# A change to a kernel

A Trainium2 kernel in Tile. Each change is traced through the code before it is run; then its result is given, and at the end why.

## The inputs

From the reference program:

~~~python
kernel_name = 'mk_hybrid_d1_jaxref_r4_0a2a10'
~~~

The reference program's inputs, by name, type and shape:

~~~text
L0_attn_a_x: float32 [4, 1024, 256]
L0_attn_a_W_in: float32 [3, 256, 256]
L0_attn_a_b_in: float32 [3, 256]
L0_attn_a_params_log: float32 [3, 256]
L0_attn_a_W_mid: float32 [2, 256, 256]
L0_attn_a_b_mid: float32 [2, 256]
L0_attn_a_w1_w: float32 [256, 256]
L0_attn_a_w1_b: float32 [256]
L0_attn_a_w2_w: float32 [256, 256]
L0_attn_a_w2_b: float32 [256]
L0_attn_a_ln_g: float32 [256]
L0_attn_a_ln_b: float32 [256]
L0_attn_b_Wq: float32 [512, 256]
L0_attn_b_Wkv_down: float32 [64, 256]
L0_attn_b_Wk_up: float32 [512, 64]
L0_attn_b_Wv_up: float32 [512, 64]
L0_attn_b_Wo: float32 [256, 512]
L0_ffn_weight: float32 [256, 256]
L0_ffn_bias: float32 [256]
L0_ffn_so_conv_w: float32 [64, 4]
L0_ffn_so_conv_b: float32 [64]
L0_ffn_so_gamma: float32 [64]
L0_ffn_so_beta: float32 [64]
L0_ffn_so_lin_w: float32 [256, 64]
L0_ffn_so_lin_b: float32 [256]
L0_ffn_si_conv_w: float32 [64, 4]
L0_ffn_si_conv_b: float32 [64]
L0_ffn_si_gamma: float32 [64]
L0_ffn_si_beta: float32 [64]
L0_ffn_si_lin_w: float32 [256, 64]
L0_ffn_si_lin_b: float32 [256]
~~~

## The kernel

This version passes the check below. Parts that the changes do not touch are left out, as marked.

~~~python
import math
from contextlib import ExitStack, nullcontext
from itertools import chain
import concourse.bass as bass
import concourse.tile as tile
from concourse import mybir
from concourse._compat import with_exitstack
from concourse.masks import make_identity
F32 = mybir.dt.float32
I32 = mybir.dt.int32
F32R = mybir.dt.float32r
BF16 = mybir.dt.bfloat16
# ... lines 13 to 17 left out
P = 128
B = 4
T = 1024
D = 256
KD = D // P
TPB = T // P
NT = B * TPB
NBLK = B * T // 512
HEADS = 8
HD = 64
PAIRS = HEADS // 2
TOPK = 32
EPS = 1e-5
V_BIN = 0
V_PAR = 6
V_BMID = 12
# ... lines 34 to 39 left out
NV = 27
# ... lines 41 to 56 left out
def exp_exact(nc, pool, x, n, tag):
    def new(s, dt=F32):
        return pool.tile([P, n], dt, tag=f"{tag}_{s}", name=f"{tag}_{s}")
    xc, k, f, q, p2, out = new("x"), new("k"), new("f"), new("q"), new("p", I32), new("o")
    nc.vector.tensor_scalar(xc, x, -87.0, 88.0, ALU.max, ALU.min)
    nc.vector.tensor_scalar(k, xc, 1.0 / math.log(2.0), 12582912.0, ALU.mult, ALU.add)
    nc.vector.tensor_scalar(k, k, 12582912.0, None, ALU.subtract)
    nc.vector.scalar_tensor_tensor(f, k, -0.693359375, xc, ALU.mult, ALU.add)
    nc.vector.scalar_tensor_tensor(f, k, 2.12194440054690583e-4, f, ALU.mult, ALU.add)
    nc.vector.tensor_scalar(q, f, 1.0 / math.factorial(7), None, ALU.mult)
    for i in range(6, 0, -1):
        nc.vector.scalar_tensor_tensor(q, q, 1.0 / math.factorial(i), f, ALU.add, ALU.mult)
    nc.vector.tensor_scalar(p2, k, 127.0, 8388608.0, ALU.add, ALU.mult)
    nc.vector.scalar_tensor_tensor(out, q, 1.0, p2.bitcast(F32), ALU.add, ALU.mult)
    return out
def cos_sin(nc, pool, theta, n):
# ... lines 73 to 75 left out
    nc.vector.tensor_scalar(k, theta, 1.0 / (2.0 * math.pi), 12582912.0, ALU.mult, ALU.add)
    nc.vector.tensor_scalar(k, k, 12582912.0, None, ALU.subtract)
# ... lines 78 to 80 left out
    nc.vector.scalar_tensor_tensor(z, k, -c1, theta, ALU.mult, ALU.add)
    nc.vector.scalar_tensor_tensor(z, k, -c2, z, ALU.mult, ALU.add)
    nc.vector.scalar_tensor_tensor(z, k, -c3, z, ALU.mult, ALU.add)
# ... lines 84 to 86 left out
    for i in (9, 7, 5, 3):
        sign = 1.0 if i % 4 == 1 else -1.0
        nc.vector.scalar_tensor_tensor(s, s, sign / math.factorial(i), z2, ALU.add, ALU.mult)
    nc.vector.scalar_tensor_tensor(s, s, 1.0, z, ALU.add, ALU.mult)
    nc.vector.tensor_scalar(c, z2, 1.0 / math.factorial(12), None, ALU.mult)
    for i in (10, 8, 6, 4, 2):
        sign = 1.0 if i % 4 == 0 else -1.0
        nc.vector.scalar_tensor_tensor(c, c, sign / math.factorial(i), z2, ALU.add, ALU.mult)
    nc.vector.tensor_scalar(c, c, 1.0, None, ALU.add)
    for _ in range(2):
        nc.vector.scalar_tensor_tensor(t, s, -2.0, s, ALU.mult, ALU.mult)
        nc.vector.scalar_tensor_tensor(s, s, 2.0, c, ALU.mult, ALU.mult)
        last = nc.vector.tensor_scalar(c, t, 1.0, None, ALU.add).ins
    return c, s, last
def layer_norm(nc, pool, tag, views, rstd=None, shift=None):
# ... lines 102 to 106 left out
    for i, v in enumerate(views):
        st = pool.tile([P, 6], F32, tag=f"{tag}_st", name=f"{tag}_st", bufs=4)
        nc.vector.bn_stats(st, v)
        nc.vector.bn_aggr(mv[:, i, :], st)
    rsqrt(nc, pool, tag, mv[:, :, 1], rstd)
    nc.vector.scalar_tensor_tensor(shift, mv[:, :, 0], -1.0, rstd, ALU.mult, ALU.mult)
    return rstd, shift
def normalized_t(nc, pool, psum, tag, ptag, views, rstd, shift, ident):
    pt = psum.tile([P, KD, len(views) * P], ptag, "pt")
    for i in range(len(views)):
        xn = pool.tile([P, D], F32, tag="fx_xn", name="xn", bufs=2)
        nc.scalar.activation(xn, views[i], AF.Identity, bias=shift[:, i : i + 1], scale=rstd[:, i : i + 1])
        for k in range(KD):
            nc.tensor.transpose(pt[:, k, i * P : (i + 1) * P], xn[:, k * P : (k + 1) * P], ident)
    return pt
def warm(nc, pool, func):
    t = pool.tile([P, 1], F32, tag="warm", name="warm")
    nc.gpsimd.memset(t, 0.0)
    nc.scalar.activation(t, t, func)
def split(nc, hi, lo, src):
    last = nc.scalar.copy(hi, src).ins
    nc.vector.tensor_tensor(lo, src, hi.bitcast(F32), ALU.subtract)
    return last
def products(nc, dst, pairs, start=True, stop=True):
# ... lines 131 to 141 stand in the diff
        nc = self.nc = tc.nc
        self.ident, self.vecs, self.brow, self.psum = ident, vecs, brow, psum
        cp = ctx.enter_context(tc.tile_pool(name="lru_c", bufs=1))
        self.sp = ctx.enter_context(tc.tile_pool(name="lru_s", bufs=2))
        self.wp = ctx.enter_context(tc.tile_pool(name="lru_w", bufs=1))
# ... lines 147 to 194 stand in the diff
                else:
# ... lines 196 to 210 stand in the diff
        rstd, shift = layer_norm(nc, self.sp, "lx", xs)
        for j in range(2):
            r = slice(2 * j, 2 * j + 2)
            pt = normalized_t(nc, self.sp, self.psum, "lx", "pt", xs[r], rstd[:, r], shift[:, r], self.ident)
            last = split(nc, *(v[:, :, j * 256 : (j + 1) * 256] for v in xnt), pt)
# ... lines 216 to 245 stand in the diff
        nc.vector.tensor_tensor(hi, ui, cc, ALU.mult)
# ... lines 247 to 268 stand in the diff
        n = len(tiles) * P
        ot, zt = bufs or self.buffers()
# ... lines 271 to 281 stand in the diff
            for k in range(KD):
                nc.tensor.matmul(
                    pz, w[:, k, 2, c * P : (c + 1) * P], ot[:, k, :], start=(k == 0), stop=(k == KD - 1)
                )
            last_gelu = nc.scalar.activation(zt[:, c, :], pz, AF.Gelu, bias=vecs[:, V_B1 + c : V_B1 + c + 1])
        self.last_gelu = last_gelu.ins
        yield
        for c in range(KD):
            pz = self.psum.tile([P, 512], tag, "pz2")[:, 0:n]
            for k in range(KD):
                nc.tensor.matmul(
                    pz, w[:, k, 3, c * P : (c + 1) * P], zt[:, k, :], start=(k == 0), stop=(k == KD - 1)
                )
            nc.vector.scalar_tensor_tensor(
                ot[:, c, :], pz, vecs[:, V_B2 + c : V_B2 + c + 1], ot[:, c, :], ALU.add, ALU.add
            )
        yield
        pys = []
        for j in range(len(tiles) // 2):
            py = self.psum.tile([P, 2, D], "pu" if tag == "pu" else "py", "py")
            for i in range(2):
                tk = slice((2 * j + i) * P, (2 * j + i + 1) * P)
                for k in range(KD):
                    nc.tensor.transpose(py[:, i, k * P : (k + 1) * P], ot[:, k, tk], self.ident)
            pys += [py[:, 0, :], py[:, 1, :]]
        rstd, shift = layer_norm(nc, sp, f"ly{len(tiles)}", pys)
        gain, base = self.brow[:, 0, :], self.brow[:, 1, :]
        for q, tile_q in enumerate(tiles):
            xt = xs[tile_q]
            yn = sp.tile([P, D], F32, tag="yn", name="yn", bufs=3)
            if last:
                nc.gpsimd.tensor_tensor(xt, xt, base, ALU.add)
            self.last_yn = nc.scalar.activation(
                yn, pys[q], AF.Identity, bias=shift[:, q : q + 1], scale=rstd[:, q : q + 1]
            ).ins
            if last:
                engine = nc.vector if bufs else nc.gpsimd
                engine.tensor_tensor(yn, yn, gain, ALU.mult)
                engine.tensor_tensor(xt, xt, yn, ALU.add)
            else:
                nc.gpsimd.tensor_tensor(yn, yn, gain, ALU.mult)
                nc.gpsimd.tensor_tensor(yn, yn, base, ALU.add)
                nc.gpsimd.tensor_tensor(xt, xt, yn, ALU.add)
        yield
class Ffn:
    def __init__(self, tag, tc, bp, x, w):
# ... lines 328 to 331 left out
        self.bst = bp.tile([P, NBLK + 1, 6], F32, tag="bst", name=f"bst_{tag}", bufs=2)
        self.counted = 0
        self.dram, self.turned, self.full = None, {}, {}
    def head(self, blk, sp, psum, ptag, pairs=(0, 1), xtag="fx", ttag="ft"):
        nc, w = self.nc, self.w
        if blk not in self.norm:
            self.norm[blk] = self.bp.tile([P, 2, 4], F32, tag=f"norm{blk}", name=f"norm{blk}_{self.tag}")
            self.xc[blk] = self.bp.tile([P, 512], F32, tag=f"xc{blk}", name=f"xc{blk}_{self.tag}")
        norm = self.norm[blk]
        tiles = slice(2 * pairs[0], 2 * pairs[-1] + 2)
        tokens = slice(256 * pairs[0], 256 * pairs[-1] + 256)
        n = 256 * len(pairs)
        layer_norm(
            nc, sp, f"fx{len(pairs)}", self.x[blk * 4 : blk * 4 + 4][tiles], norm[:, 0, tiles], norm[:, 1, tiles]
        )
        yield
        tt = sp.tile([P, KD, 512], F32, tag=ttag, name="ft", bufs=1 if ttag == "ft" else 2)[:, :, 0:n]
        for i, j in enumerate(pairs):
            r = slice(2 * j, 2 * j + 2)
            xs = self.x[blk * 4 + 2 * j : blk * 4 + 2 * j + 2]
            pt = normalized_t(nc, sp, psum, xtag, ptag, xs, norm[:, 0, r], norm[:, 1, r], w.ident)
            nc.scalar.copy(tt[:, :, i * 256 : (i + 1) * 256], pt)
            yield
        if self.dram:
            if blk not in self.turned:
                self.turned[blk] = self.dram.tile([P, KD, 512], F32, tag=f"tt{blk}", name=f"tt{blk}")
            nc.sync.dma_start(self.turned[blk][:, :, tokens], tt)
        pc = psum.tile([P, 512], ptag, "pc")[:, 0:n]
        for k in range(KD):
            nc.tensor.matmul(pc[k * 64 : (k + 1) * 64, :], w.cw[:, k, :], tt[:, k, :], start=True, stop=True)
        c = self.xc[blk][:, tokens]
        self.convolved = nc.scalar.activation(c, pc, AF.Identity, bias=w.vecs[:, V_CB : V_CB + 1]).ins
        nc.vector.bn_stats(self.bst[:, self.counted, :], c)
        self.counted += 1
        yield
# ... lines 367 to 383 left out
    def load(self, blk, sp, tag="ta"):
# ... lines 385 to 392 left out
    def ahead(self, blk, sp, psum, tag):
        nc = self.nc
        tt = self.load(blk, sp)
        self.full[blk] = self.dram.tile([P, 4, D], F32, tag=f"pf{blk}", name=f"pf{blk}")
        for j in range(2):
            pf = psum.tile([P, 2, D], tag, "pfa")
# ... lines 399 to 406 left out
        return self.nc.scalar.activation(x, x, AF.Gelu, bias=self.bt, scale=self.bs).ins
    def tile(self, i, sp, psum, tags, out=None, fast=False, parts=None, tt=None):
# ... lines 409 to 411 left out
        blk, tk = i // 4, slice((i % 4) * P, (i % 4 + 1) * P)
        full = None
        if blk in self.full:
            full = sp.tile([P, D], F32, tag="full", name="full")
            nc.sync.dma_start(full, self.full[blk][:, i % 4, :])
        pl = psum.tile([P, 2, D], tags[0], "pl")
        self.logits_product(pl, i)
# ... lines 419 to 425 left out
        for s in range(2):
            self.ordered(nc.vector.max, m8[:, s, 0, :], pl[:, s, :])
        nc.gpsimd.tensor_scalar(nm, m8[:, :, 0, 0], -1.0, 0.0, ALU.mult, ALU.add)
        for s in range(2):
            nc.scalar.activation(
                ex[:, s, :], pl[:, s, :], AF.Exp, bias=nm[:, s : s + 1], accum_out=ssum[:, s : s + 1]
            )
            self.last_exp = nc.scalar.activation(e8[:, s, :], m8[:, s, 0, :], AF.Exp, bias=nm[:, s : s + 1]).ins
# ... lines 434 to 440 left out
        pool.tensor_tensor(ex, ex, wk, ALU.subtract)
# ... lines 442 to 445 left out
        norm = self.norm[blk]
        if full is not None:
            nc.vector.scalar_tensor_tensor(full, full, rs[:, 0:1], ex[:, 0, :], ALU.mult, ALU.mult)
            ob = full
        else:
            if tt is not None:
                pf = psum.tile([P, D], tags[2], "pf")
                self.full_product(pf, tt, q)
            else:
                xn = sp.tile([P, D], F32, tag="fxn", name="fxn")
                with self.tc.issue_after(self.convolved):
                    nc.scalar.activation(
                        xn, x, AF.Identity, bias=norm[:, 1, q : q + 1], scale=norm[:, 0, q : q + 1]
                    )
                pf = self.product(sp, psum, tags, xn, None, parts)
            ob = sp.tile([P, D], F32, tag="ob", name="ob")
            nc.scalar.mul(ob, pf, rs[:, 0:1])
            pool.tensor_tensor(ob, ob, ex[:, 0, :], ALU.mult)
        yield
        xg = sp.tile([P, D], F32, tag="xg", name="xg", bufs=2)
        sc = sp.tile([P, 2], F32, tag="sc", name="sc")
        pool.tensor_scalar(sc, norm[:, :, q], rs[:, 1:2], 0.0, ALU.mult, ALU.add)
        nc.scalar.activation(xg, x, AF.Identity, bias=sc[:, 1:2], scale=sc[:, 0:1])
        pool.tensor_tensor(xg, xg, ex[:, 1, :], ALU.mult)
        nc.gpsimd.tensor_tensor(x, x, ob, ALU.add)
        pi = self.product(sp, psum, tags, xg, w.bias, parts)
        if out is None or fast:
            nc.vector.tensor_tensor(x, x, pi, ALU.add)
        else:
            yi = sp.tile([P, D], F32, tag="yi", name="yi")
# ... lines 476 to 482 stand in the diff
            ins = make(*args).ins
        self.last_topk = ins if self.keep else None
    def product(self, sp, psum, tags, v, bias, parts):
        nc, w = self.nc, self.w
        px = psum.tile([P, KD, P], tags[1], "px")
        for k in range(KD):
            nc.tensor.transpose(px[:, k, :], v[:, k * P : (k + 1) * P], w.ident)
        dst = psum.tile([P, D], tags[2], "pf")
        if bias is not None:
            nc.tensor.matmul(dst, w.ones, bias, start=True, stop=False)
        if parts:
            vt = [sp.tile([P, KD, P], F32R, tag=f"vt{i}", name=f"vt{i}", bufs=1) for i in range(2)]
            split(nc, *vt, px)
            products(
                nc,
                dst,
                [([t[:, k, :] for t in vt], [t[:, k, :] for t in parts]) for k in range(KD)],
                start=bias is None,
            )
            return dst
        vt = sp.tile([P, KD, P], F32, tag="vt", name="vt", bufs=2)
        nc.scalar.copy(vt, px)
        for k in range(KD):
            nc.tensor.matmul(
                dst, vt[:, k, :], w.wf[:, k, :], start=(k == 0 and bias is None), stop=(k == KD - 1)
            )
        return dst
def attn_weights(nc, pool, psum, tag, w_attn, w_down, wqk, wvo, wd):
# ... lines 511 to 517 left out
    def halves(parts, src):
        nc.scalar.copy(parts[0], src)
        nc.gpsimd.tensor_tensor(parts[1], src, parts[0].bitcast(F32), ALU.subtract)
    halves(wd, t)
    for k in range(KD):
        pm = psum.tile([P, 512], tag, "pmw")
        for h in range(HEADS):
            nc.tensor.matmul(
                pm[:, h * HD : (h + 1) * HD],
# ... lines 527 to 532 left out
        nc.scalar.mul(t, pm, HD**-0.5)
        halves([v[:, k, :] for v in wqk], t)
        yield
    for g in range(0, PAIRS, 2):
        pm = psum.tile([P, 2, D], tag, "pmw")
        for j in range(4):
            h = 2 * g + j
            nc.tensor.matmul(
                pm[j % 2 * HD : (j % 2 + 1) * HD, j // 2, :],
# ... lines 542 to 550 left out
QB = 256
QT = QB // P
class Attention:
    def __init__(self, tc, x, ident, ident64, wqk, wvo, wd, sp, wp):
        self.nc, self.x, self.ident, self.ident64 = tc.nc, x, ident, ident64
        self.wqk, self.wvo, self.wd, self.sp, self.wp = wqk, wvo, wd, sp, wp
        self.hp = None
        self.k, self.xnt, self.qs, self.on = {}, {}, {}, {}
    def prepare(self, b, nb, psum, tag, groups=((0, 1), (2, 3)), whole=True):
        nc, sp, wp = self.nc, self.sp, self.wp
        xs = self.x[b * TPB + 4 * nb : b * TPB + 4 * nb + 4]
        xnt = self.xnt[b, nb] = [
            wp.tile([P, KD, 512], F32R, tag=f"xnt{nb}{part}", name=f"xnt{nb}{part}") for part in range(2)
        ]
        if nb == 0:
            self.k[b] = (
                wp.tile([P, T], F32R, tag="kh", name="kh", bufs=2),
                wp.tile([P, T], F32R, tag="kl", name="kl", bufs=2),
                wp.tile([P, TPB, HD], F32, tag="la", name="la", bufs=2),
            )
        for group in groups:
# ... lines 572 to 575 left out
            sl = slice(group[0] * P, (group[-1] + 1) * P)
# ... lines 577 to 583 left out
    def latents(self, b, nb, sl, psum, tag):
        nc = self.nc
        kh, kl, _ = self.k[b]
        xnt = [t[:, :, sl] for t in self.xnt[b, nb]]
        n = sl.stop - sl.start
        to = slice(nb * 512 + sl.start, nb * 512 + sl.stop)
        pm = psum.tile([P, 512], tag, "pml")[:, 0:n]
# ... lines 591 to 593 left out
        nc, (kh, kl, la) = self.nc, self.k[b]
# ... lines 595 to 601 left out
    def queries(self, b, nb, g, psum, tag):
        nc, xnt = self.nc, self.xnt[b, nb]
        qs = self.qs[b, nb, g] = self.wp.tile([P, 2, 512], F32R, tag="qs", name="qs", bufs=2)
        pm = psum.tile([P, 512], tag, "pmq")
# ... lines 606 to 613 left out
    def heads(self, b, psum):
        nc, sp, wp = self.nc, self.sp, self.hp
        kh, kl, la = self.k[b]
        pending = []
        for nb, g, qb in ((nb, g, qb) for nb in range(2) for g in range(PAIRS) for qb in range(512 // QB)):
            if g == 0:
                self.on[b, nb, qb] = [
                    wp.tile([P, PAIRS, QB], F32R, tag=f"on{qb}{part}", name=f"on{qb}{part}") for part in range(2)
# ... lines 622 to 624 left out
            for q2 in range(QT):
                tk = slice(qb * QB + q2 * P, qb * QB + (q2 + 1) * P)
                for j in range(2):
                    sc = psum.tile([P, T], "sc", "sc")
                    for i, kk in enumerate((kh, kl)):
                        for kb in range(2):
                            sl = slice(kb * 512, (kb + 1) * 512)
# ... lines 632 to 640 left out
                    for half in range(2):
# ... lines 642 to 645 left out
                        dst = pts[j][:, 4 * half : 4 * half + 4, q2 * P : (q2 + 1) * P]
# ... lines 647 to 655 left out
    def values_sum(self, pts, on, la, psum):
        nc = self.nc
        po = psum.tile([P, QB], "s", "pmo")
# ... lines 659 to 668 left out
    def output(self, b, nb, psum, tiles=range(4)):
# ... lines 670 to 697 left out
def run(*gens):
    for g in gens:
        for _ in g:
            pass
class Weights:
    pass
def ffn_weights(nc, rp, cp, w, lint, lin_t, w_ffn, rows):
    vecs = w.vecs
    grp = cp.tile([P, 32], F32, tag="grp", name="grp")
# ... lines 707 to 713 left out
    for s in range(2):
        for k in range(KD):
            nc.gpsimd.tensor_scalar(
                w.cw[:, k, s * 32 : (s + 1) * 32],
                grp,
                vecs[:, V_CW + 2 * s + k : V_CW + 2 * s + k + 1],
                0.0,
                ALU.mult,
                ALU.add,
# ... lines 723 to 728 left out
    nc.scalar.dma_start(w.wf, w_ffn)
    nc.gpsimd.memset(w.ones, 1.0)
    parts = [slice(32 * i, 32 * i + 32) for i in range(3)]
    for dst, at in ((w.linb[:, 0:D], 0), (w.linb[:, D : 2 * D], D), (w.bias, 4 * D)):
        v = rp.tile([P, D], F32, tag="v", name="v")
        nc.gpsimd.memset(v, 0.0)
        for i in range(3):
            nc.scalar.dma_start(v[32 * i : 32 * i + 1, :], rows[0:1, at : at + D])
        nc.scalar.copy(dst, v)
        nc.gpsimd.tensor_tensor(v, v, dst, ALU.subtract)
        for i in (1, 2):
            nc.scalar.copy(dst[parts[i], :], v[parts[i], :])
        nc.gpsimd.tensor_tensor(v[parts[2], :], v[parts[2], :], dst[parts[2], :], ALU.subtract)
        nc.scalar.copy(dst[parts[2], :], v[parts[2], :])
@with_exitstack
def tile_kernel(ctx: ExitStack, tc: tile.TileContext, x_in, w_lru, vecs_in, rows, w_ffn, lin_t, w_attn, w_down, out):
    nc = tc.nc
    cp = ctx.enter_context(tc.tile_pool(name="const", bufs=1))
    xp = ctx.enter_context(tc.tile_pool(name="x", bufs=1))
    bp = ctx.enter_context(tc.tile_pool(name="ffn_b", bufs=1))
    vecs = cp.tile([P, NV], F32, tag="vecs", name="vecs")
    nc.scalar.dma_start(vecs, vecs_in)
# ... lines 751 to 758 stand in the diff
    nc.scalar.copy(ident64, ident[0:HD, 0:HD])
    w = Weights()
    w.ident, w.vecs = ident, vecs
    w.wf = cp.tile([P, KD, D], F32, tag="wf", name="wf")
    lint = cp.tile([P, 2, D], F32, tag="lint", name="lint")
    w.lint = lint.rearrange("p a b -> p (a b)")
    w.ones = cp.tile([P, P], BF16, tag="ones", name="ones")
    w.linb = cp.tile([P, 2 * D], BF16, tag="linb", name="linb")
    w.bias = cp.tile([P, D], BF16, tag="bias", name="bias")
    w.cw = cp.tile([P, KD, 64], F32, tag="cw", name="cw")
    f1 = Ffn("f1", tc, bp, x, w)
    f1.dram = ctx.enter_context(tc.tile_pool(name="dram", bufs=1, space=DRAM))
    f2 = Ffn("f2", tc, bp, x, w)
    with ExitStack() as c1:
        psum = Banks(c1.enter_context(tc.tile_pool(name="ps1", space=PSUM)), {"pu": 2, "po": 2, "py": 2, "pt": 2})
        brow = c1.enter_context(tc.tile_pool(name="brow", bufs=1)).tile([P, 2, D], F32, tag="brow", name="brow")
# ... lines 775 to 793 stand in the diff
                with tc.issue_after(lru.evacuated[7]):
                    for blk in range(4, NBLK):
                        load_x(nc.scalar, blk)
                    ffn_weights(
# ... lines 798 to 808 stand in the diff
            run(f1.head(blk, lru.sp, psum, "pt"))
# ... lines 810 to 816 stand in the diff
            next(halves[i])
        with tc.issue_after(lru.last_gelu):
            run(f1.head(NBLK - 3, lru.sp, psum, "pt"))
        with tc.issue_after(lru.last_yn):
            run(f1.head(NBLK - 2, lru.sp, psum, "pt"))
        run(*(f1.head(NBLK - 1, lru.sp, psum, "pu", (i,), "lx", "zt") for i in range(2)))
    with ExitStack() as c2:
        sp = c2.enter_context(tc.tile_pool(name="at_s", bufs=2))
        wp = c2.enter_context(tc.tile_pool(name="at_w", bufs=1))
        two = lambda shape, name: [wp.tile(shape, F32R, tag=f"{name}{i}", name=f"{name}{i}") for i in range(2)]
        wqk, wvo, wd = two([P, KD, HEADS * HD], "wqk"), two([P, PAIRS, D], "wvo"), two([P, KD, P], "wd")
        wfs = two([P, KD, D], "wf")
        nc.scalar.copy(wfs[0], w.wf)
        nc.gpsimd.tensor_tensor(wfs[1], w.wf, wfs[0].bitcast(F32), ALU.subtract)
        at = Attention(tc, x, ident, ident64, wqk, wvo, wd, sp, wp)
        with ExitStack() as c4:
            psum = Banks(
                c4.enter_context(tc.tile_pool(name="ps4", space=PSUM)), {"pl": 2, "px": 1, "pf": 2, "at": 3}
            )
            fp = c4.enter_context(tc.tile_pool(name="f_t", bufs=4))
            weights = attn_weights(nc, fp, psum, "at", w_attn, w_down, wqk, wvo, wd)
            f1.norm_scale(sp)
            tts = [f1.load(blk, fp, f"tt{blk}") for blk in range(2)]
            f1.gelu(0)
            with tc.issue_after(f1.gelu(1)):
                for blk in range(2, NBLK):
                    g = f1.gelu(blk)
            with tc.issue_after(g):
                warm(nc, sp, AF.Exp)
            tiles = [
                f1.tile(i, fp, psum, ("pl", "px", "pf"), fast=i == TPB - 1, tt=tts[i // 4]) for i in range(TPB)
            ]
            aheads = chain(*(f1.ahead(blk, fp, psum, "pf") for blk in range(2, NBLK)))
            first = at.prepare(0, 0, psum, "at")
            second = at.prepare(0, 1, psum, "at", ((0, 1), (2,), (3,)), False)
            queries = at.queries(0, 0, 0, psum, "at")
            places = {4: [first] * 2, 5: [first] * 3 + [at.values(0, 0, psum, "at")], 7: [queries] + [second] * 4}
            f1.keep = True
            next(tiles[0])
            logits = f1.last_logits
            for i in range(TPB + 1):
                if i + 1 < TPB:
                    next(tiles[i + 1])
                if i < TPB:
                    next(tiles[i])
                    next(tiles[i])
                    with tc.issue_after(logits):
                        next(weights, None)
                if i:
                    run(tiles[i - 1])
# ... lines 867 to 870 left out
            run(second)
            f1.keep, f1.last_topk = False, None
        psum = Banks(c2.enter_context(tc.tile_pool(name="ps2", space=PSUM)), {"sc": 2, "t": 2, "s": 2})
        at.hp = c2.enter_context(tc.tile_pool(name="at_h", bufs=1))
        fp = c2.enter_context(tc.tile_pool(name="f_s", bufs=2))
        for b in range(B):
            side = [
                (nb * 32 + 8 * g - 7, at.queries(b, nb, g, psum, "s"), 1)
                for nb in range(2)
                for g in range(PAIRS)
                if nb or g
            ]
            side.append((33, at.output(b, 0, psum), 1))
            side.append((40, f2.head(2 * b, sp, psum, "s"), 2))
            if b:
                side.append((2, at.output(b - 1, 1, psum), 1))
                side.append((8, f2.head(2 * b - 1, sp, psum, "s"), 2))
            if b == 0:
                side.append((1, at.values(0, 1, psum, "s"), 1))
            if b == B - 1:
                side.append((63, at.output(b, 1, psum, range(2)), 1))
                side.append((64, f2.head(NBLK - 1, sp, psum, "s", (0,)), 1))
            if b < B - 1:
                side += [(12 + 4 * i, f1.tile((b + 1) * TPB + i, fp, psum, "sss", parts=wfs), [0, 2, 8, 1]) for i in range(TPB)]
                side.append((38, chain(at.prepare(b + 1, 0, psum, "s"), at.values(b + 1, 0, psum, "s")), 1.5))
                side.append((55, at.queries(b + 1, 0, 0, psum, "s"), 1))
                side.append((52, chain(at.prepare(b + 1, 1, psum, "s"), at.values(b + 1, 1, psum, "s")), 1.5))
            merge(at.heads(b, psum), side)
        run(at.output(B - 1, 1, psum, range(2, 4)), f2.head(NBLK - 1, sp, psum, "s", (1,)))
    with ExitStack() as c3:
        psum = Banks(c3.enter_context(tc.tile_pool(name="ps3", space=PSUM)), {"pl": 2, "px": 3, "pf": 3})
        fp = c3.enter_context(tc.tile_pool(name="f_e", bufs=4))
        f2.norm_scale(fp)
        with tc.issue_after(f2.convolved):
# ... lines 905 to 911 stand in the diff
                next(tiles[i + 1])
            if i == 0:
                logits = f2.last_logits
            if i < NT:
                next(tiles[i])
                with tc.issue_after(logits):
                    next(tiles[i])
            if i:
                run(tiles[i - 1])
            if i == 1:
                with tc.issue_after(f2.last_exp):
                    for blk in range(1, NBLK):
                        f2.gelu(blk)
def kernel(**inputs):
    import numpy as np
    import concourse.bacc as bacc
    from concourse.bass_utils import run_bass_kernel_spmd
    a = {k: np.asarray(v) for k, v in inputs.items()}
    la, lb, lf = "L0_attn_a_", "L0_attn_b_", "L0_ffn_"
    def chunks(v):
        return v.reshape(-1, P).T
    vecs = np.concatenate(
        [
            chunks(a[la + "b_in"]),
            chunks(a[la + "params_log"]),
            chunks(a[la + "b_mid"]),
            chunks(a[la + "w1_b"]),
            chunks(a[la + "w2_b"]),
        ]
        + [
            np.stack([a[lf + "so_" + n], a[lf + "si_" + n]]).reshape(2, KD, 32).transpose(1, 0, 2).reshape(P, 1)
            for n in ("conv_b", "gamma", "beta")
        ]
        + [chunks(a[lf + "so_conv_w"].reshape(D)), chunks(a[lf + "si_conv_w"].reshape(D))],
        axis=1,
    )
    rows = np.concatenate(
        [
            a[lf + "so_lin_b"],
            a[lf + "si_lin_b"],
            a[la + "ln_g"],
            a[la + "ln_b"],
            a[lf + "bias"],
# ... lines 955 to 963 stand in the diff
        return v.reshape(HEADS, HD, -1).transpose(1, 0, 2)
    w_attn = np.concatenate(
        [
            np.concatenate([heads(a[lb + "Wq"]), heads(a[lb + "Wk_up"])], axis=2),
            np.concatenate([heads(a[lb + "Wo"].T), heads(a[lb + "Wv_up"])], axis=2),
        ],
        axis=0,
    )
    wdt = a[lb + "Wkv_down"].T.reshape(KD, P, HD).transpose(1, 0, 2)
    w_down = np.concatenate([wdt, wdt], axis=2)
    arrays = {
        "in_x": a[la + "x"].reshape(B * T, D),
        "in_w_lru": w_lru,
        "in_vecs": vecs,
        "in_rows": rows,
        "in_w_ffn": w_ffn,
        "in_lin_t": lin_t,
        "in_w_attn": w_attn,
        "in_w_down": w_down,
    }
    arrays = {k: np.ascontiguousarray(v) for k, v in arrays.items()}
    nc = bacc.Bacc("TRN2", target_bir_lowering=False, num_devices=1)
    args = [nc.dram_tensor(k, v.shape, F32, kind="ExternalInput").ap() for k, v in arrays.items()]
    args.append(nc.dram_tensor("out_0", (B * T, D), F32, kind="ExternalOutput").ap())
# ... lines 988 to 990 left out
    return r.results[0]["out_0"].reshape(B, T, D)
~~~

## The check

Each version is built for the chip and then run in the instruction-level simulator with its race detector on. The run must end, and the outputs must be finite and agree with the reference within bounds. A version can fail by a data race, a semaphore race, a deadlock, NaN or inf, wrong values, a read of memory that it has not written, or a refusal by the build. The simulator fills memory that was never written with NaN and refuses most reads of bytes that still belong to an earlier tile. Tile gives a tile its slot at its first write; tiles of one tag take their slots in the order in which the code first writes them, while other ready work may be reordered; a deadlock over slots is found when the kernel is built.

## Change 1, to the kernel above

~~~diff
--- before.py
+++ after.py
@@ -131,11 +131,17 @@
     terms = [(x, y) for a, b in pairs for x, y in ((a[0], b[0]), (a[0], b[1]), (a[1], b[0]))]
     for i, (x, y) in enumerate(terms):
         nc.tensor.matmul(dst, x, y, start=start and i == 0, stop=stop and i == len(terms) - 1)
+def by_block(v):
+    return [
+        v[b * T : (b + 1) * T, :].rearrange("(q p r) d -> r p q d", p=P, r=CH)[r] for b in range(B) for r in range(CH)
+    ]
 class Banks:
     def __init__(self, pool, bufs):
         self.pool, self.bufs = pool, bufs
     def tile(self, shape, tag, name):
         return self.pool.tile(shape, F32, tag=tag, name=name, bufs=self.bufs[tag])
+CH = 2
+TC = T // CH
 class Lru:
     def __init__(self, tc, ctx, ident, vecs, brow, w_lru, psum):
         self.tc = tc
@@ -147,48 +153,56 @@
         self.cp = cp
         self.evacuated, self.scanned, self.xnt_first = [], [], None
         w = self.w = cp.tile([P, KD, 4, D], F32, tag="w", name="w_lru")
-        self.w_in = []
+        wt = self.wt = cp.tile([P, KD, 2, D], F32, tag="wt", name="wt")
+        self.w_o = cp.tile([P, KD, D], F32, tag="w_o", name="w_o")
+        self.w_in, self.w_mid = {0: [], 1: []}, {1: [[w[:, k, e, :] for e in range(2)] for k in range(KD)]}
         for e in range(3):
-            stage = self.sp.tile([P, KD, D], F32, tag="ot", name="stage")
+            stage = self.w_o if e == 2 else self.sp.tile([P, KD, D], F32, tag="ot", name="stage")
             nc.scalar.dma_start(stage, w_lru[:, :, e])
-            parts = [cp.tile([P, KD, D], F32R, tag=f"w{e}{i}", name=f"w{e}{i}") for i in range(2)]
+            parts = self.two(f"w{e}")
             nc.scalar.copy(parts[0], stage)
             nc.gpsimd.tensor_tensor(parts[1], stage, parts[0].bitcast(F32), ALU.subtract)
-            self.w_in.append(parts)
+            self.w_in[1].append(parts)
+            if e == 1:
+                nc.scalar.dma_start(wt, w_lru[:, :, 7:9])
         for e in (slice(3, 5), slice(5, 7)):
             nc.scalar.dma_start(w[:, :, e.start - 3 : e.stop - 3], w_lru[:, :, e])
-    def tables(self):
+    def two(self, name):
+        return [self.cp.tile([P, KD, D], F32R, tag=f"{name}{i}", name=f"{name}{i}") for i in range(2)]
+    def tables(self, between):
         nc, cp, vecs = self.nc, self.cp, self.vecs
         par = exp_exact(nc, cp, vecs[:, V_PAR : V_PAR + 6], 6, "par")
         nc.scalar.mul(self.w[:, :, 1, :], self.w[:, :, 1, :], -1.0)
-        levels = T.bit_length() - 1
+        levels = TC.bit_length()
         ang = cp.tile([P, levels, KD], F32, tag="ang", name="ang")
         powers = cp.tile([P, levels, KD], F32, tag="powers", name="powers")
         for l in range(levels):
             nc.gpsimd.memset(powers[:, l, :], float(2**l))
         nc.vector.tensor_tensor(ang, powers, par[:, None, 2:4].to_broadcast([P, levels, KD]), ALU.mult)
         cn, sn, self.turns = cos_sin(nc, cp, ang.rearrange("p l c -> p (l c)"), levels * KD)
+        nnu = cp.tile([P, KD], F32, tag="nnu", name="nnu")
+        nc.vector.tensor_scalar(nnu, par[:, 0:2], -1.0, None, ALU.mult)
+        rad = exp_exact(nc, cp, nnu, KD, "rad")
+        lam = cp.tile([P, 2, KD], F32, tag="lam", name="lam")
+        for i, v in enumerate((cn, sn)):
+            nc.vector.tensor_tensor(lam[:, i, :], rad, v[:, 0:KD], ALU.mult)
+        self.rad = cp.tile([P, KD], F32, tag="rad2", name="rad2")
+        nc.vector.tensor_tensor(self.rad, rad, rad, ALU.mult)
         self.gam = par[:, 4:6]
-        gb = self.gb = cp.tile([P, 2, KD], F32, tag="gb", name="gb")
-        for e in range(2):
-            nc.vector.tensor_tensor(gb[:, e, :], self.gam, vecs[:, V_BIN + 2 * e : V_BIN + 2 * e + 2], ALU.mult)
-        ob = self.ob = cp.tile([P, KD], F32, tag="ob", name="ob")
-        nc.vector.tensor_tensor(ob, vecs[:, V_BIN + 4 : V_BIN + 6], vecs[:, V_BMID : V_BMID + 2], ALU.add)
-        nc.vector.tensor_tensor(ob, ob, vecs[:, V_BMID + 2 : V_BMID + 4], ALU.subtract)
-        self.ends = cp.tile([P, 2, KD], F32, tag="ends", name="ends")
-        ct = self.ct = cp.tile([P, KD, T], F32, tag="ct", name="ct")
-        st = self.st = cp.tile([P, KD, T], F32, tag="st", name="st")
+        self.first_weights(lam)
+        between()
+        ct = self.ct = cp.tile([P, KD, TC], F32, tag="ct", name="ct")
+        st = self.st = cp.tile([P, KD, TC], F32, tag="st", name="st")
         nc.gpsimd.memset(ct[:, :, 0:1], 1.0)
         nc.gpsimd.memset(st[:, :, 0:1], 0.0)
-        self.doubled = []
-        for l in range(levels):
+        for l in range(levels - 1):
             n = 2**l
             for c in range(KD):
                 t1 = self.wp.tile([P, 512], F32, tag="u0", name="t1", bufs=4)
                 t2 = self.wp.tile([P, 512], F32, tag="u1", name="t2", bufs=4)
                 c0, s0 = ct[:, c, 0:n], st[:, c, 0:n]
                 c1, s1 = ct[:, c, n : 2 * n], st[:, c, n : 2 * n]
-                ca, sa = (v[:, l * KD + c : l * KD + c + 1] for v in (cn, sn))
+                ca, sa = (v[:, (l + 1) * KD + c : (l + 1) * KD + c + 1] for v in (cn, sn))
                 if c == 0:
                     nc.vector.tensor_scalar(t1[:, 0:n], s0, sa, None, ALU.mult)
                     nc.vector.tensor_scalar(t2[:, 0:n], c0, sa, None, ALU.mult)
@@ -196,15 +210,78 @@
                     nc.scalar.mul(t1[:, 0:n], s0, sa)
                     nc.scalar.mul(t2[:, 0:n], c0, sa)
                 nc.vector.scalar_tensor_tensor(c1, c0, ca, t1[:, 0:n], ALU.mult, ALU.subtract)
-                self.tabled = nc.vector.scalar_tensor_tensor(s1, s0, ca, t2[:, 0:n], ALU.mult, ALU.add).ins
-                self.doubled.append(self.tabled)
-        with self.tc.issue_after(self.tabled):
-            self.radii(par)
-    def radii(self, par):
-        nc, cp = self.nc, self.cp
-        nnu = cp.tile([P, KD], F32, tag="nnu", name="nnu")
-        nc.vector.tensor_scalar(nnu, par[:, 0:2], -1.0, None, ALU.mult)
-        self.rad = exp_exact(nc, cp, nnu, KD, "rad")
+                nc.vector.scalar_tensor_tensor(s1, s0, ca, t2[:, 0:n], ALU.mult, ALU.add)
+    def first_weights(self, lam):
+        nc, cp, vecs, wt = self.nc, self.cp, self.vecs, self.wt
+        self.turn = [[lam[:, i, k : k + 1] for i in range(2)] for k in range(KD)]
+        tw = [self.sp.tile([P, KD, D], F32, tag="zt", name=f"tw{e}") for e in range(2)]
+        for k in range(KD):
+            self.turned(tw[0][:, k, :], wt[:, k, 0, :], wt[:, k, 1, :], k, -1)
+            self.turned(tw[1][:, k, :], wt[:, k, 1, :], wt[:, k, 0, :], k, 1)
+        for e in range(2):
+            pw = self.psum.tile([P, KD, D], "po", "pw")
+            for i in range(KD):
+                for k in range(KD):
+                    nc.tensor.transpose(
+                        pw[:, i, k * P : (k + 1) * P], tw[e][:, k, i * P : (i + 1) * P], self.ident
+                    )
+            parts = self.two(f"f{e}")
+            split(nc, *parts, pw)
+            self.w_in[0].append(parts)
+        gf = cp.tile([P, 2, KD], F32, tag="gf", name="gf")
+        gb = self.gb = cp.tile([P, 2, KD], F32, tag="gb", name="gb")
+        t = cp.tile([P, 2, KD], F32, tag="gt", name="gt")
+        for e in range(2):
+            nc.gpsimd.tensor_tensor(gf[:, e, :], self.gam, vecs[:, V_BIN + 2 * e : V_BIN + 2 * e + 2], ALU.mult)
+        for e in range(2):
+            nc.gpsimd.tensor_tensor(gb[:, e, :], gf[:, e, :], lam[:, 0, :], ALU.mult)
+            nc.gpsimd.tensor_tensor(t[:, e, :], gf[:, 1 - e, :], lam[:, 1, :], ALU.mult)
+            nc.gpsimd.tensor_tensor(gb[:, e, :], gb[:, e, :], t[:, e, :], ALU.add if e else ALU.subtract)
+            nc.gpsimd.tensor_tensor(gb[:, e, :], gb[:, e, :], gf[:, e, :], ALU.add)
+        self.gf = gf
+    def output_weights(self):
+        nc, cp, vecs, w, wt = self.nc, self.cp, self.vecs, self.w, self.wt
+        gw = [self.sp.tile([P, KD, D], F32, tag="zt", name=f"gw{e}") for e in range(2)]
+        for e in range(2):
+            for k in range(KD):
+                nc.scalar.mul(gw[e][:, k, :], w[:, k, e, :], self.gam[:, k : k + 1])
+        pm = self.psum.tile([P, KD, D], "po", "pm")
+        for i in range(KD):
+            ri = slice(i * P, (i + 1) * P)
+            nc.tensor.matmul(pm[:, i, :], self.ident, self.w_o[:, i, :], start=True, stop=False)
+            for k in range(KD):
+                for e in range(2):
+                    nc.tensor.matmul(
+                        pm[:, i, :], wt[:, k, e, ri], gw[e][:, k, :], start=False, stop=(k == KD - 1 and e == 1)
+                    )
+        parts = self.two("f2")
+        split(nc, *parts, pm)
+        self.w_in[0].append(parts)
+        wm = cp.tile([P, KD, 2, D], F32, tag="wm", name="wm")
+        for k in range(KD):
+            self.turned(wm[:, k, 0, :], w[:, k, 0, :], w[:, k, 1, :], k, 1)
+            self.turned(wm[:, k, 1, :], w[:, k, 1, :], w[:, k, 0, :], k, -1)
+        self.w_mid[0] = [[wm[:, k, e, :] for e in range(2)] for k in range(KD)]
+        ob = self.ob = cp.tile([P, CH, KD], F32, tag="ob", name="ob")
+        nc.gpsimd.tensor_tensor(ob[:, 1, :], vecs[:, V_BIN + 4 : V_BIN + 6], vecs[:, V_BMID : V_BMID + 2], ALU.add)
+        nc.gpsimd.tensor_tensor(ob[:, 1, :], ob[:, 1, :], vecs[:, V_BMID + 2 : V_BMID + 4], ALU.subtract)
+        pb = self.psum.tile([P, KD], "po", "pb")
+        for c in range(KD):
+            terms = [(k, e) for k in range(KD) for e in range(2)]
+            for i, (k, e) in enumerate(terms):
+                nc.tensor.matmul(
+                    pb[:, c : c + 1],
+                    w[:, k, e, c * P : (c + 1) * P],
+                    self.gf[:, e, k : k + 1],
+                    start=(i == 0),
+                    stop=(i == len(terms) - 1),
+                )
+        nc.vector.tensor_tensor(ob[:, 0, :], ob[:, 1, :], pb, ALU.add)
+    def turned(self, dst, a, b, k, sign):
+        nc = self.nc
+        t = self.sp.tile([P, D], F32, tag="yn", name="turned", bufs=3)
+        nc.scalar.mul(t, b, self.turn[k][1])
+        nc.vector.scalar_tensor_tensor(dst, a, self.turn[k][0], t, ALU.mult, ALU.add if sign > 0 else ALU.subtract)
     def head(self, xs):
         nc = self.nc
         xnt = [self.wp.tile([P, KD, 512], F32R, tag=f"xnt{i}", name=f"xnt{i}", bufs=4) for i in range(2)]
@@ -216,30 +293,34 @@
             if self.xnt_first is None:
                 self.xnt_first = last
         return xnt
-    def inputs(self, dst, e, c, xnt, tokens, stop=True):
+    def inputs(self, dst, r, e, c, xnt, tokens, start=True, stop=True):
         co = slice(c * P, (c + 1) * P)
         products(
             self.nc,
             dst,
-            [([t[:, k, co] for t in self.w_in[e]], [t[:, k, tokens] for t in xnt]) for k in range(KD)],
+            [([t[:, k, co] for t in self.w_in[r][e]], [t[:, k, tokens] for t in xnt]) for k in range(KD)],
+            start=start,
             stop=stop,
         )
-    def states(self, xnt, nb, c, first=False):
+    def states(self, xnts, c, first=False):
         nc, wp = self.nc, self.wp
         u = []
         for e in range(2):
-            pu = self.psum.tile([P, 512], "pu", "pu")
-            self.inputs(pu, e, c, xnt, slice(0, 512))
-            ue = wp.tile([P, 512], F32, tag=f"u{e}", name=f"u{e}", bufs=4)
+            pu = self.psum.tile([P, TC], "pu", "pu")
+            for r in (1, 0):
+                self.inputs(pu, r, e, c, xnts[r], slice(0, TC), start=r == 1, stop=r == 0)
+            ue = wp.tile([P, TC], F32, tag=f"u{e}", name=f"u{e}", bufs=4)
             last = nc.scalar.activation(
                 ue, pu, AF.Identity, bias=self.gb[:, e, c : c + 1], scale=self.gam[:, c : c + 1]
             )
             self.evacuated.append(last.ins)
             u.append(ue)
         ur, ui = u
-        tokens = slice(nb * 512, (nb + 1) * 512)
-        cc, ss = self.ct[:, c, tokens], self.st[:, c, tokens]
-        hr, hi = h = [wp.tile([P, 512], F32, tag=f"h{e}{c}", name=f"h{e}{c}", bufs=3) for e in range(2)]
+        cc, ss = self.ct[:, c, :], self.st[:, c, :]
+        full = [wp.tile([P, TC + 1], F32, tag=f"h{e}{c}", name=f"h{e}{c}", bufs=2) for e in range(2)]
+        for v in full:
+            nc.gpsimd.memset(v[:, 0:1], 0.0)
+        hr, hi = h = [v[:, 1 : TC + 1] for v in full]
         other = nc.vector if first else nc.gpsimd
         nc.vector.tensor_tensor(hr, ur, cc, ALU.mult)
         other.tensor_tensor(ur, ur, ss, ALU.mult)
@@ -247,22 +328,19 @@
         nc.gpsimd.tensor_tensor(ui, ui, ss, ALU.mult)
         nc.vector.tensor_tensor(hr, hr, ui, ALU.add)
         nc.vector.tensor_tensor(hi, hi, ur, ALU.subtract)
-        rb = self.rad[:, c : c + 1].to_broadcast([P, 512])
-        ends = [self.ends[:, e, c : c + 1] for e in range(2)]
-        for e in range(2):
-            nc.vector.tensor_tensor_scan(h[e], rb, h[e], ends[e] if nb else 0.0, ALU.mult, ALU.add)
-            if nb == 0:
-                nc.scalar.copy(ends[e], h[e][:, 511:512])
+        rb = self.rad[:, c : c + 1].to_broadcast([P, TC])
+        for v in h:
+            nc.vector.tensor_tensor_scan(v, rb, v, 0.0, ALU.mult, ALU.add)
         nc.gpsimd.tensor_tensor(ur, hr, ss, ALU.mult)
         other.tensor_tensor(ui, hi, ss, ALU.mult)
         nc.vector.tensor_tensor(hr, hr, cc, ALU.mult)
         nc.vector.tensor_tensor(hi, hi, cc, ALU.mult)
         nc.vector.tensor_tensor(hr, hr, ui, ALU.subtract)
         self.scanned.append(nc.vector.tensor_tensor(hi, hi, ur, ALU.add).ins)
-        return h
+        return full
     def buffers(self):
         return [self.sp.tile([P, KD, 512], F32, tag=t, name=t, bufs=n) for t, n in (("ot", 2), ("zt", 2))]
-    def outputs(self, xs, xnt, h, pairs, last, tag="po", bufs=None):
+    def outputs(self, r, xs, xnt, h, pairs, last, tag="po", bufs=None):
         nc, w, sp, vecs = self.nc, self.w, self.sp, self.vecs
         tiles = range(2 * pairs[0], 2 * pairs[-1] + 2)
         sl = slice(tiles[0] * P, (tiles[-1] + 1) * P)
@@ -271,11 +349,13 @@
         for c in range(KD):
             co = slice(c * P, (c + 1) * P)
             po = self.psum.tile([P, 512], tag, "po")[:, 0:n]
-            self.inputs(po, 2, c, xnt, sl, stop=False)
-            terms = [(w[:, k, e, co], h[k][e][:, sl]) for k in range(KD) for e in range(2)]
-            for i, (lt, r) in enumerate(terms):
-                nc.tensor.matmul(po, lt, r, start=False, stop=(i == len(terms) - 1))
-            nc.scalar.activation(ot[:, c, :], po, AF.Identity, bias=self.ob[:, c : c + 1])
+            self.inputs(po, r, 2, c, xnt, sl, stop=False)
+            terms = [
+                (self.w_mid[r][k][e][:, co], h[k][e][:, sl.start + r : sl.stop + r]) for k in range(KD) for e in range(2)
+            ]
+            for i, (lt, v) in enumerate(terms):
+                nc.tensor.matmul(po, lt, v, start=False, stop=(i == len(terms) - 1))
+            nc.scalar.activation(ot[:, c, :], po, AF.Identity, bias=self.ob[:, r, c : c + 1])
             yield
         for c in range(KD):
             pz = self.psum.tile([P, 512], "pu", "pz")[:, 0:n]
@@ -476,7 +556,7 @@
             nc.scalar.copy(yi, pi)
             nc.gpsimd.tensor_tensor(x, x, yi, ALU.add)
         if out is not None:
-            nc.sync.dma_start(out[i * P : (i + 1) * P, :], x)
+            nc.sync.dma_start(out[i // 4][:, i % 4, :], x)
         yield
     def ordered(self, make, *args):
         with self.tc.issue_after(self.last_topk) if self.last_topk else nullcontext():
@@ -751,8 +831,9 @@
     blocks = [xp.tile([P, 4, D], F32, tag=f"x{blk}", name=f"x{blk}") for blk in range(NBLK)]
     x = [t[:, q, :] for t in blocks for q in range(4)]
     def load_x(engine, blk):
-        engine.dma_start(blocks[blk], x_in[blk * 512 : (blk + 1) * 512, :].rearrange("(q p) d -> p q d", p=P))
+        engine.dma_start(blocks[blk], by_block(x_in)[blk])
     load_x(nc.sync, 0)
+    load_x(nc.sync, 1)
     ident = cp.tile([P, P], F32, tag="ident", name="ident")
     make_identity(nc, ident)
     ident64 = cp.tile([HD, HD], F32R, tag="ident64", name="ident64")
@@ -775,19 +856,17 @@
         lru = Lru(tc, c1, ident, vecs, brow, w_lru, psum)
         xb = [x[4 * k : 4 * k + 4] for k in range(NBLK)]
         xnt = [lru.head(xb[0])]
-        load_x(nc.sync, 1)
-        lru.tables()
+        lru.tables(lambda: xnt.append(lru.head(xb[1])))
         with tc.issue_after(lru.xnt_first):
             for blk in range(2, 4):
                 load_x(nc.scalar, blk)
-        h = [[lru.states(xnt[0], 0, c, first=c == 0) for c in range(KD)]]
-        with tc.issue_after(lru.doubled[18]):
-            xnt.append(lru.head(xb[1]))
+        h = [[lru.states(xnt, c, first=c == 0) for c in range(KD)]]
+        lru.output_weights()
         with tc.issue_after(lru.evacuated[3]):
             nc.scalar.dma_start(brow.rearrange("p a b -> p (a b)"), rows[0, 2 * D : 4 * D].partition_broadcast(P))
         with tc.issue_after(lru.scanned[0]):
-            xnt.append(lru.head(xb[2]))
-        h.append([lru.states(xnt[1], 1, c) for c in range(KD)])
+            xnt += [lru.head(xb[k]) for k in (2, 3)]
+        h.append([lru.states(xnt[2:4], c) for c in range(KD)])
         for k in range(NBLK):
             last = k >= NBLK - 2
             if k == 1:
@@ -798,11 +877,11 @@
                         nc, c1.enter_context(tc.tile_pool(name="rows", bufs=1)), cp, w, lint, lin_t, w_ffn, rows
                     )
             if k < NBLK - 1:
-                run(lru.outputs(xb[k], xnt[k], h[k], (0, 1), last))
-            if k + 2 < NBLK:
-                h.append([lru.states(xnt[k + 2], (k + 2) % 2, c) for c in range(KD)])
-            if 2 < k + 3 < NBLK:
-                xnt.append(lru.head(xb[k + 3]))
+                run(lru.outputs(k % CH, xb[k], xnt[k], h[k // CH], (0, 1), last))
+            if k + 4 < NBLK:
+                xnt.append(lru.head(xb[k + 4]))
+                if k % CH:
+                    h.append([lru.states(xnt[k + 3 : k + 5], c) for c in range(KD)])
             if 2 <= k < NBLK - 2:
                 run(f1.head(k - 2, lru.sp, psum, "pt"))
         for blk in range(4, NBLK - 3):
@@ -810,7 +889,7 @@
         k = NBLK - 1
         ot, zt = lru.buffers()
         halves = [
-            lru.outputs(xb[k], xnt[k], h[k], (i,), last, tag, [v[:, :, c : c + 256] for v in (ot, zt)])
+            lru.outputs(k % CH, xb[k], xnt[k], h[k // CH], (i,), last, tag, [v[:, :, c : c + 256] for v in (ot, zt)])
             for i, tag, c in ((0, "pu", 0), (1, "po", 256))
         ]
         for i in (0, 0, 1, 0, 1, 0, 1, 0, 1, 1):
@@ -905,7 +984,7 @@
             warm(nc, fp, AF.Gelu)
         with tc.issue_after(f2.gelu(0)):
             warm(nc, fp, AF.Exp)
-        tiles = [f2.tile(i, fp, psum, ("pl", "px", "pf"), out, fast=i >= NT - 2) for i in range(NT)]
+        tiles = [f2.tile(i, fp, psum, ("pl", "px", "pf"), by_block(out), fast=i >= NT - 2) for i in range(NT)]
         next(tiles[0])
         for i in range(NT + 1):
             if i + 1 < NT:
@@ -955,9 +1034,16 @@
         ]
     )[None]
     w_lru = np.concatenate(
-        [a[la + "W_in"], a[la + "W_mid"], a[la + "w1_w"][None], a[la + "w2_w"][None]], axis=0
+        [
+            a[la + "W_in"],
+            a[la + "W_mid"],
+            a[la + "w1_w"][None],
+            a[la + "w2_w"][None],
+            a[la + "W_in"][0:2].transpose(0, 2, 1),
+        ],
+        axis=0,
     )
-    w_lru = w_lru.reshape(7, KD, P, D).transpose(2, 1, 0, 3)
+    w_lru = w_lru.reshape(9, KD, P, D).transpose(2, 1, 0, 3)
     w_ffn = a[lf + "weight"].reshape(KD, P, D).transpose(1, 0, 2)
     lin_t = np.stack([a[lf + "so_lin_w"].T, a[lf + "si_lin_w"].T])
     def heads(v):
~~~

### Trace

1. Hunks in order.
 - Hunk 1 adds `by_block`, `CH = 2` and `TC = 512`. It touches DRAM access patterns only.
 - Hunk 2 (`Lru.__init__`, `tables`) adds `wt` and `w_o`, makes `w_in` and `w_mid` dictionaries, shortens `ct`/`st` to [P, 2, 512], and adds `lam` and `rad2`. It calls `first_weights` and then `between()`, and drops `ends`, `radii` and `doubled`.
 - Hunk 3 adds `first_weights`, `output_weights` and `turned`. They use tags `zt`, `yn`, `po`, `f00`..`f21`, `gf`, `gt`, `wm` and a reshaped `ob`.
 - Hunks 4 to 6 (`inputs`, `states`, `outputs`) make one scan per batch, with `h` tiles of 513 columns, `bufs=2`, column 0 cleared, and a shift by `r`.
 - Hunk 7 stores the output through `out[i // 4][:, i % 4, :]`.
 - Hunks 8 to 11 change `load_x`, the order of heads and states in the main loop, and the final halves.
 - Hunks 12 and 13 pass `by_block(out)` and extend `w_lru` to 9 matrices on the host.

2. Layout. `"(q p r) d -> r p q d"` with p=128, r=2 over 1024 rows gives q=4. Block k=2b+r then holds the tokens of parity r of batch b, as [128, 4, 256]. This matches `blocks[blk]`. The store at i=0 goes to block 0, q=0; at i=17 to block 4, q=1; at i=31 to block 7, q=3. It is the same map as the load, so token order is restored at the end. `CH` is defined below `by_block`, but is looked up only when the function is called. Closed.

3. Host weights. The count is 3 + 2 + 1 + 1 + 2 = 9, which matches `reshape(9, KD, P, D)`. The DMA slice `w_lru[:, :, 7:9]` is [P, 2, 2, 256], equal to the shape of `wt`. Each transposed matrix puts the state on partitions, which `self.turn[k]` needs as a [P, 1] scalar per state. Closed.

4. Tables. `TC.bit_length()` is 10, the same number as the old `T.bit_length() - 1`. The loop runs l=0..8. At l=0, n=1 and column (l+1)*2+c carries the angle 2θ; at l=4, n=16 and the angle is 32θ; at l=8, n=256 and the angle is 512θ, filling 256..511. So `ct[m]` = cos(2mθ) and all 512 columns are written. `self.rad` is `rad * rad`, which is right for a scan over every second token. Closed.

5. Algebra of the odd states. `tw[0]` = wt0·re − wt1·im and `tw[1]` = wt1·re + wt0·im, which is λ times the input matrix. The transposes write `pw[:, i, k*P : (k+1)*P]`, so partition i is input and column k is state, as `inputs` reads it. `gb` is gf·λ + gf in both components. The accumulation runs r=1 with `start=True, stop=False`, then r=0 with `start=False, stop=True`: one group per bank, its first matmul alone starting it. Closed.

6. Algebra of the even outputs. Column 0 of `full` is memset to 0, and column 1+m holds the state at odd token 2m+1. For r=0 the slice starts at `sl.start`, the state before the even token; for r=1 it starts one later. The last slice for r=1 is 1..513, inside 513 columns. `wm` uses w0·re + w1·im and w1·re − w0·im with `w` plane 1 already negated, which applied to `h` gives the real part of C·λ·h. `ob[:, 0, :]` adds `pb`. Closed.

7. PSUM groups in `output_weights`. Could the second `start` in the bank of `pm` damage group i=0? The Trainium skill's PSUM page states that the first matmul of a group clears the written bits over the bank and quadrants, not the data. Group 0 has issued its last accumulation before group 1 starts, so its sums stay. The columns of `pb` follow the same pattern. Operands are fp32 in SBUF and outputs are PSUM; `split` reads PSUM on the scalar and vector engines only. Closed.

8. Names and rings. `w_in[0]` receives f0 and f1 inside `tables` and f2 in `output_weights`; the first `outputs` comes after both. `zt` takes `tw0`, `tw1`, then `gw0`, `gw1` in two slots, each pair consumed in code order. `xnt` has 4 slots: heads 0, 1, 2, 3 fill them, and head 4 follows the last reader of xnt[0], `outputs` at k=0. `h` has 2 slots: h[2] is written at k=1, after `outputs` 0 and 1 have read h[0]. No cycle in these. `evacuated` has 4 entries per `states` call, so index 3 exists after h[0] and index 7 after h[1]. Closed.

9. Who writes each x block before its head? `load_x(nc.sync, 0)` and `load_x(nc.sync, 1)` come before `Lru`. Blocks 2 and 3 are loaded by `for blk in range(2, 4)` after `lru.tables`, ahead of `xnt += [lru.head(xb[k]) for k in (2, 3)]`. Blocks 4 to 7 are loaded only in the loop, under `if k == 1:` by `for blk in range(4, NBLK): load_x(nc.scalar, blk)`.

 NBLK = 4*1024/512 = 8. Loop by hand:
 - k=0: `if k == 1` is false. `outputs` for block 0 runs. `k + 4 < NBLK` is 4 < 8, so `xnt.append(lru.head(xb[k + 4]))` reads `xb[4]`, that is `blocks[4]`.
 - k=1: only now is `blocks[4]` loaded, then `head(xb[5])` runs.
 - k=3: `head(xb[7])` is after its load.

 The question is whether anything writes `blocks[4]` earlier. The tile has its own tag `x4` in pool `x` and no other printed writer precedes this point. The old line was `if 2 < k + 3 < NBLK: xnt.append(lru.head(xb[k + 3]))`, which reached block 4 at k=1, after the load. The lookahead grew by one iteration while the load stayed put.

10. Can the scheduler mend this? Tile derives dependencies from the order in which accesses are traced. With the read traced first, the later DMA becomes a write after that read, not its producer. So `layer_norm(nc, self.sp, "lx", xs)` in `head`, through `nc.vector.bn_stats(st, v)`, reads tile `x4` with no write at all. The read meets a tile without data. This holds on every schedule.

11. The remaining places are quieter. At the end `k % CH` = 1 and `h[k // CH]` = h[3], written at k=3. `f1.head` reads blocks only after their outputs.

12. Weighing. The mathematics and the slot rings close. The one fault is certain: the head of block 4 is traced at k=0, before the load traced at k=1. It is a read of memory never written; NaN or wrong values would only be its later consequences, so the forecast is a failure for an unwritten read.

Verdict before the run: it reads memory that it has not written, or goes out of bounds (chance of passing: 3 in 100).

### Result

The version read memory that it had not written, or went out of bounds.

~~~text
RuntimeError: Attempt to read data for sbuf tensor x4_70 (id: 11) accessed memory that's uninitialized
~~~

## Trying a fix

Step 9 found this fault: tile `x4_70` in the message is tag `x4`, read by `lru.head(xb[4])` at k=0. Its load must be traced earlier, so the guard becomes `if k == 0:`, which covers blocks 4 to 7 and keeps the lookahead.

~~~diff
--- before.py
+++ after.py
@@ -870,5 +870,5 @@
         for k in range(NBLK):
             last = k >= NBLK - 2
-            if k == 1:
+            if k == 0:
                 with tc.issue_after(lru.evacuated[7]):
                     for blk in range(4, NBLK):
~~~

The load of block 4 is now traced before its head, so the head waits for it. `evacuated[7]` already exists: two `states` lists give eight entries before the loop. `ffn_weights` moves ahead of `outputs` 0 but takes none of its printed results, and the space total stays. The remaining risk is a wrong value or race that the unwritten read hid, or a left-out line of `ffn_weights`; a pass is likely. Chance of passing: 85 in 100.

The patched version passed the check.

The run confirms the cause: with the load traced first, the whole version passes, though the patched version was not run on a chip. It cures the fault and keeps the longer lookahead. It gives up the later place of `ffn_weights`, which moves ahead of `outputs` 0 with the loads although the fault did not need that. The pass covers the change as a whole and proves no hunk singly.

## Why change 1 failed

Tile derives dependencies from traced order: a read traced before a tile's first write gets no producer, and the later DMA only becomes a write after that read. The run shows the first half, a read that no write had preceded; that the later DMA then waits for the read was not tested. Before the change, `2 < k + 3 < NBLK` reached block 4 at k=1, below the load.

A chip would be harmed too (not run): the head of block 4 would normalize whatever bytes lay there, and the load would come too late for it.

The trace in hindsight. Step 9 decided it: the hand-run of k=0 against the load at k=1, with step 10 giving why no dependency mends it. Both agree with the message and with the patched version's pass.

False in step 8: "`evacuated` has 4 entries per `states` call". Each call handles one `c` and appends once per `e`, so 2; four is the count for both `c`. The conclusions on indices 3 and 7 stand.

False in step 1: hunk 2 "drops `ends`, `radii` and `doubled`". The call and the definition of `radii` go in hunk 3, and so does `self.doubled.append`; hunk 2 drops only the creation of the `ends` tile and of the `doubled` list. Also false in step 1: hunk 1 "touches DRAM access patterns only". Its `TC` also sizes `ct`, `st` and the tiles of `states`, and its `CH` sizes `ob`.

The patched version's pass agrees with steps 2 to 8 on the weight algebra, the rings and the layout, without testing any of them alone.

To carry over. When a software-pipelined loop gets a longer lookahead, run its first trip by hand and find, for each tile that the lookahead now reads, the load that is traced before it; a load gated on a fixed trip number does not move with the lookahead.
